# A change to a kernel

A Trainium2 kernel in raw Bass. Each change is traced through the code before it is run; then its result is given, and at the end why.

## The inputs

From the reference program:

~~~python
kernel_name = 'mk_gnn_resnorm_d4_gnn_r16_92e58b'
~~~

The reference program's inputs, by name, type and shape:

~~~text
x: float32 [12500, 64]
src: int32 [400000]
dst: int32 [400000]
edge_type_2: int32 [400000]
edge_weight: float32 [400000]
edge_weight_n2: float32 [400000]
L0_gnn_relation_emb: float32 [2, 64]
L0_gnn_att_w: float32 [128, 1]
L0_gnn_att_b: float32 [1]
L0_gnn_W_w: float32 [64, 64]
L0_gnn_W_b: float32 [64]
L1_gnn_W: float32 [64, 64]
L1_gnn_b: float32 [64]
~~~

## The kernel

This version passes the check below. Parts that the changes do not touch are left out, as marked.

~~~python
import concourse.bass as bass
from concourse import mybir
from concourse.alu_op_type import AluOpType as ALU
from contextlib import ExitStack
F32, I32, I16, BF16 = mybir.dt.float32, mybir.dt.int32, mybir.dt.int16, mybir.dt.bfloat16
ACT = mybir.ActivationFunctionType
AX = mybir.AxisListType
ds = bass.ds
P = 128
N, F, E = 12500, 64, 400000
C = E // P
GC = 5
NG = C // GC
Q = 125
CQ = C // Q
HQ = CQ // GC
GE = GC * P
T = (N + P - 1) // P
NP = T * P
LAST = N - (T - 1) * P
BT_ = 7
NB = T // BT_
BACK = [(0, 4), (4, BT_)]
BN = BT_ * P
KEYS = 2 * NP
ROWS = KEYS + P
EPS = 1e-5
NTAB = 3
XW = F + 1
C6 = 1350
CD = 1400
NT = (C - CD) // GC
G0 = CD // GC
D = 6
DT = 5 * T
DX = D * T
BX = 8
WD = 64
WC = 94
FAR = 65536.0
NOWHERE = 1048576.0
R = 6
OHR = 3
BR = 10
PSD = 4
FZ = 14
C0 = 1200
G00 = C0 // GC
NT0 = NG - G00
MSGS = 2
IDXS = 4
PARTS = [(0, 200, (5,), 4), (200, 300, (3, 2), 4), (300, 500, (2, 2, 1), 4), (500, 700, (1, 1, 1, 1, 1), 3),
         (700, 1050, (1, 1, 1, 1, 1), 4), (1050, C6, (1, 1, 1, 1, 1), 5),
         (C6, CD, (1, 1, 1, 1, 1), D)]
BLOCKS = [(g + sum(parts[:i]), k) for a, b, parts, _ in PARTS for g in range(a, b, GC) for i, k in enumerate(parts)]
NBLK = len(BLOCKS)
BLOCK_OF = [b for b, (_, k) in enumerate(BLOCKS) for _ in range(k)]
def rows_of(c):
    return next((d for _, b, _, d in PARTS if c < b), WD)
ROWS_OF = [rows_of(c) for c, _ in BLOCKS]
def hot_after(b):
    c = BLOCKS[b][0] + BLOCKS[b][1] - 1
    if c >= C6:
        return BLOCK_OF[max(c - BX, C6 - 1)]
    return BLOCK_OF[c - BR] if c >= BR else -1
NB0 = BLOCK_OF[C0 - 1] + 1
def segments(blocks_n, width, slack):
    first, base = [], None
    for b in range(blocks_n):
        at = N * (BLOCKS[b][0] / C) ** 2
        if base is None or at - base > width - D - slack:
            first.append(b)
            base = at
    return first + [blocks_n], [s for s, (a, z) in enumerate(zip(first, first[1:] + [blocks_n])) for _ in range(a, z)]
SEGS, SEG_OF = segments(NBLK, WC, 4)
NSEG = len(SEGS) - 1
SEGS0, SEG_OF0 = segments(NB0, WD, 5)
NS0 = len(SEGS0) - 1
def slots(seg_of, block_cost, zone_cost, zones_per, slots_n, first):
    blocks_n, segs_n = len(seg_of), seg_of[-1] + 1
    per = (sum(block_cost) + segs_n * zones_per * zone_cost) / (slots_n - 6 - first)
    blocks, zones = [0], [0]
    b = z = 0
    spent = 0.0
    for n in range(slots_n):
        due = per * (n + 1 - first)
        while spent < due and z < segs_n * zones_per and b and z < zones_per * (seg_of[b - 1] + 1) and \
                (b == blocks_n or seg_of[b] != seg_of[b - 1]) and b == blocks[-1]:
            z += 1
            spent += zone_cost
        while spent < due and b < blocks_n and (b == 0 or seg_of[b] == seg_of[b - 1] or
                                                (z == zones_per * seg_of[b] and b == blocks[-1])):
            b += 1
            spent += block_cost[b - 1]
        blocks.append(b)
        zones.append(z)
    assert b == blocks_n and z == segs_n * zones_per
    return blocks, zones
def trailing_slots(block_cost, zone_cost):
    work = []
    for s_ in range(NSEG + 1):
        blocks = list(range(SEGS[s_], SEGS[s_ + 1])) if s_ < NSEG else []
        zones = [(max(len(blocks) // 5, 2) + z * len(blocks) * 7 // (10 * FZ), z) for z in range(FZ if s_ else 0)]
        for i, b in enumerate(blocks):
            work += [(zone_cost, False) for at, _ in zones if at == i] + [(block_cost[b], True)]
        work += [(zone_cost, False) for at, _ in zones if at >= len(blocks)]
    per = sum(cost for cost, _ in work) / (NT - 6)
    blocks, zones = [0], [0]
    i, spent = 0, 0.0
    for n in range(NT):
        b, z = blocks[-1], zones[-1]
        while i < len(work) and spent < per * (n + 1):
            cost, is_block = work[i]
            if not is_block and z % FZ == 0 and (zones[-1] < z or blocks[-1] < SEGS[z // FZ + 1]):
                break
            spent, i, b, z = spent + cost, i + 1, b + is_block, z + (not is_block)
        blocks.append(b)
        zones.append(z)
    assert blocks[-1] == NBLK and zones[-1] == NSEG * FZ
    for s_ in range(2, NSEG):
        freed = next(n for n in range(NT) if zones[n + 1] >= (s_ - 1) * FZ)
        assert freed < next(n for n in range(NT) if blocks[n + 1] > SEGS[s_])
    return blocks, zones
BLOCK_END, ZONE_END = trailing_slots(
    [max(0.17 * k * d, 0.12 * k * d + 0.14 * d + 0.2) for (_, k), d in zip(BLOCKS, ROWS_OF)], 1.5)
QD, QT = 170, 45
NQD, NQT = -(-CD // QD), -(-NT // QT)
def lists_in(per_layer, l, q):
    n = [2, 3, 3]
    return 16 * (sum(n[k] * len(range(q % 2, per_layer, 2)) for k in range(l)) + n[l] * (q // 2 + 1))
NU = -(-T // 4)
BLOCK0_END, ZONE0_END = slots(SEG_OF0, [0.13 * k * d + 0.24 * d for (_, k), d in zip(BLOCKS[:NB0], ROWS_OF)],
                              2.4, NU, NT0, 8)
def gathered(l, n):
    per_layer = (NT - n % R + R - 1) // R
    return (l * per_layer + n // R + 1) * 16 * GC
def padded(n):
    return -(-n // 8) * 8
ND, ND0, NTT = padded(NBLK), padded(NB0), padded(NT)
NCB = CD - C0
XB_AT = [min(n for n in range(NT0) if BLOCK0_END[n + 1] > SEGS0[s_]) for s_ in range(NS0)]
def landed(n):
    return [16 * (1 + len(range(k, n, NTAB))) for k in range(NTAB)]
def xw_loads(n):
    return 16 * sum(GC if G00 + m < G0 else 1 for m in range(n % 2, n + 1, 2))
SLICES = [(0, 28), (28, 56), (56, 84), (84, T)]
ACC_CLEARS = [(0, 8), (8, 12), (12, NB)]
def acc_cleared(l):
    return NB - 1 + len(ACC_CLEARS) * l
ZONES = [(2 * (z * (T // 2) // FZ), 2 * ((z + 1) * (T // 2) // FZ)) for z in range(FZ)]
def program(nc, x, src, dst, edge_type_2, edge_weight, edge_weight_n2, rel, att_w, att_b, W0, b0, W1, b1, out):
    ctx = ExitStack()
    with ctx:
        def sb(name, shape, dt=F32):
            return ctx.enter_context(nc.sbuf_tensor(name, shape, dt))
        def sem(name):
            return ctx.enter_context(nc.semaphore(name))
        tables = [nc.dram_tensor(f"table{k}", (ROWS, F), F32, kind="Internal").ap() for k in range(NTAB)]
        xt = [nc.dram_tensor(f"xt{l}", (NP, F), F32, kind="Internal").ap() for l in range(3)]
        key_rows = nc.dram_tensor("key_rows", (NG, GE), I16, kind="Internal").ap()
        cmin_d = nc.dram_tensor("cmin_d", (1, C), I32, kind="Internal").ap()
        base_d = nc.dram_tensor("base_d", (1, C), F32, kind="Internal").ap()
        bad_d = nc.dram_tensor("bad_d", (E,), F32, kind="Internal").ap()
        nbad_d = nc.dram_tensor("nbad_d", (1, 4 * NG), I32, kind="Internal").ap()
        nq_d = nc.dram_tensor("nq_d", (1, Q), F32, kind="Internal").ap()
        src_d, dst_d = (nc.dram_tensor(f"{n}_d", (P, C), F32, kind="Internal").ap() for n in ("src", "dst"))
        deg_d = nc.dram_tensor("deg_d", (1, NP), F32, kind="Internal").ap()
        w_d = nc.dram_tensor("w_d", (2, P, C), F32, kind="Internal").ap()
        AR = 11700
        mem = sb("mem", [P, AR + 2 * CQ * P + 4 * C])
        big = mem[:, AR:AR + 2 * CQ * P + 2 * C]
        src_i, dst_l = (mem[:, AR + 2 * CQ * P + k * C:AR + 2 * CQ * P + (k + 1) * C] for k in (2, 3))
        src_i = src_i.bitcast(I32)
        y = big[:, 0:2 * CQ * P]
        w1_c, w12_c = (big[:, 2 * CQ * P + k * C:2 * CQ * P + (k + 1) * C] for k in range(2))
        dinfo = sb("dinfo", [1, ND0 + 40 + padded(NCB)], I16)
        ginfo = sb("ginfo", [1, ND + NTT + 32], I32)
        xs = sb("xs", [P, T * XW])
        acc = sb("acc", [P, NP])
        arena = mem[:, 0:AR]
        key_f = arena[:, 0:C]
        same = arena[:, 3125:3765].bitcast(BF16)
        oh = arena[:, 3765:4085].bitcast(BF16)
        keyb = arena[:, 4085:4725].bitcast(I16)
        bts = arena[0:WD, 4725:4725 + GE]
        msg = arena[:, 5365:5365 + MSGS * GC * F]
        blk0 = arena[:, 6005:6005 + BR * DT // 2].bitcast(BF16)
        lo0 = arena[:, 8455:8455 + BR * P].bitcast(BF16)
        at_sb = [arena[:, 9735 + p * 512:9735 + (p + 1) * 512] for p in range(2)]
        xb = [arena[:, 10759 + p * P:10759 + (p + 1) * P] for p in range(2)]
        xw = [arena[0:WD, 11015 + p * GC * F:11015 + (p + 1) * GC * F] for p in range(2)]
        iota_i = arena[:, 9735:9735 + DT].bitcast(I32)
        zeros = arena[:, 8455:8455 + ROWS * F // P // 16]
        tsum = arena[:, 2910:2910 + BN]
        zb = [arena[:, at:at + BT_ * F] for at in (4702, 7390)]
        hb = [arena[:, at:at + BT_ * F] for at in (5150, 7838)]
        zT = [arena[0:F + 1, at:at + BN] for at in (3806, 6494)]
        GW = GC * XW
        gbuf = arena[:, 0:R * GW]
        OW = GC * WD
# ... lines 201 to 209 left out
        fix_oh = los[:, 0:P]
        fkey = arena[:, 5500:5500 + P // 2].bitcast(I16)
        fkcol = arena[:, 5564:5565].bitcast(I16)[:, 0:1]
        fkf = arena[:, 5565:5566]
        fsame = arena[:, 5600:5600 + P]
# ... lines 215 to 238 left out
        att = sb("att", [P, 2 * T])
        alone, no_deg = att[:, 0:T], att[:, T:2 * T]
        zatt = sb("zatt", [P, T])
        stat = sb("stat", [P, 3 * T])
        attw, relb = (stat[:, k * 2 * F:(k + 1) * 2 * F] for k in range(2))
        cmin = stat[0:Q, 256:256 + CQ].bitcast(I32)
        base_q = mem[0:Q, AR - 45:AR - 45 + CQ]
        nb_q = stat[0:Q, 282:282 + HQ]
        nq = stat[0:Q, 288:289]
        nb_i = mem[0:Q, AR - 20:AR - 20 + HQ * 4].bitcast(I32)
        wlim = sb("wlim", [Q, 1])
        epsc = sb("epsc", [P, 1])
        raw = [acc[0:Q, k * CQ * P:(k + 1) * CQ * P] for k in range(3)] + \
              [y[0:Q, k * CQ * P:(k + 1) * CQ * P] for k in range(2)]
        r_dst, r_src, r_key, r_w, r_w2 = raw
        key16 = acc[0:Q, 3 * CQ * P:3 * CQ * P + CQ * P // 2].bitcast(I16)
        cm_i = w1_c[0:1, :].bitcast(I32)
        cm_f = w12_c[0:1, :]
        brow = w1_c[0:1, :]
        bmin, segb, boff = (arena[0:1, 3125 + k * ND:3125 + k * ND + NBLK] for k in range(3))
        rows0 = 3125 + 3 * ND
        segb0, boff0 = (arena[0:1, rows0 + k * ND0:rows0 + k * ND0 + NB0] for k in range(2))
        beside = 8455 + zeros.shape[1]
        gmin = arena[0:1, beside:beside + NT]
        rows1 = beside + NTT
        sbase, sbase0 = arena[0:1, rows1:rows1 + NSEG], arena[0:1, rows1 + 32:rows1 + 32 + NS0]
        nq_row = w_in[0:1, 0:Q]
        assert NSEG <= 32 and NS0 <= 40 and rows0 + 2 * ND0 <= 8455 and rows1 + 32 + NS0 <= 9735
        STAGED = AR + 2 * CQ * P + 2 * NTAB * BN
        offs0_i, bases0_i, cbase_i = (
            dinfo[:, sum(m[:k]):sum(m[:k + 1])] for m in [(ND0, 40, padded(NCB))] for k in range(3))
        offs_i, cols_i, bases_i = (
            ginfo[:, sum(m[:k]):sum(m[:k + 1])] for m in [(ND, NTT, 32)] for k in range(3))
        si = y[:, 0:CD].bitcast(I32)
        badr = r_src
        kd = dst_l[:, 0:CD]
        nslo = src_i[:, 0:CD].bitcast(F32)
        nkt = key_f[:, 0:C0]
        DENSE_AT = 9730
        dense = [mem[:, DENSE_AT + p * WC * T:DENSE_AT + (p + 1) * WC * T] for p in range(2)]
        LISTS_AT = DENSE_AT + 2 * WC * T
        kd_q, nslo_q, wd_q, src_q, dst_q, wt_q = ([mem[:, at + p * n:at + (p + 1) * n] for p in range(2)] for n, at in (
            [(QD, LISTS_AT + 2 * k * QD) for k in range(3)] + [(QT * GC, LISTS_AT + 6 * QD + 2 * k * QT * GC) for k in range(3)]))
        assert LISTS_AT + 6 * (QD + QT * GC) <= AR + 2 * CQ * P + 4 * C
        win = big[:, 0:2 * WD * T]
        stage = [big[:, 2 * CQ * P + p * NTAB * BN:2 * CQ * P + (p + 1) * NTAB * BN] for p in range(2)]
        ps = ctx.enter_context(nc.psum_tensor("ps", [P, 4096], F32))
        BK = 512
        ps_bt = ps[0:WD, 0:GE]
        ps_m = ps[:, 2 * BK:2 * BK + GC * F]
        ps_pair = [ps[:, (3 + 2 * p) * BK:(5 + 2 * p) * BK] for p in range(2)]
        ps_tr0 = [ps[:, (3 + p) * BK:(4 + p) * BK] for p in range(2)]
# ... lines 291 to 296 left out
        iota_pairs = ps[:, 7 * BK:7 * BK + DT // 2].bitcast(I32)
        iota_p = ps[:, 7 * BK:7 * BK + DT // 2].bitcast(I16)
        ps_T = [ps[0:F + 1, 4 * p * BK:4 * p * BK + BN] for p in range(2)]
        ps_B = ps_O = [ps[:, (2 + p) * BK:(2 + p) * BK + BT_ * F] for p in range(2)]
# ... lines 301 to 305 left out
        key16_done, keyrow_w, list_done, tr_done, dch, zeros_done = (sem(n) for n in (
            "key16_done", "keyrow_w", "list_done", "tr_done", "dch", "zeros_done"))
# ... lines 308 to 314 left out
        scat = [sem(f"scat{k}") for k in range(NTAB)]
        blk0_done, lo0_done, lo0_step, blk0_sum, d0_add = (sem(n) for n in (
            "blk0_done", "lo0_done", "lo0_step", "blk0_sum", "d0_add"))
        at_ps, at_done, s_sum, s_add, cleared0, codes_done, xb_zero = (sem(n) for n in (
# ... lines 319 to 348 left out
        def wait_alone(eng, sem_, value):
            eng.wait_ge(sem_, value)
            if not isinstance(value, int):
                eng.sem_inc(passed, 1)
        class Row:
            def __init__(self, eng, nm, row, most, at_once=8):
                self.eng, self.row, self.most, self.at_once = eng, row, most, at_once
                self.values = ()
            def value(self, i):
                if i % self.at_once == 0:
                    self.values = ()
                    _, self.values = nc.values_load_multi_w_load_instructions(
                        self.row[:, i:i + self.at_once], engines=[self.eng.engine], min_val=0, max_val=self.most,
                        skip_runtime_bounds_check_because="the row is clamped to these bounds where it is made",
                        bass_reorder=False)
                return self.values[i % self.at_once]
        class Fix:
            def __init__(self, eng, nm):
                self.eng = eng
                self.r = [eng.alloc_register(f"{nm}{k}") for k in range(4)]
                self.n = eng.alloc_register(f"{nm}_n")
            def total(self):
                self.eng.load(self.r, tot_i[0:1, 0:4])
                return self.eng.snap(self.r[0], min_val=0, max_val=E)
            def group(self, g):
                self.eng.load(self.r, badg[:, ds(g * 4, 4)])
                return self.eng.snap(self.r[0], min_val=0, max_val=GE)
            def next(self):
                self.eng.reg_add(self.n, self.n, 1)
                return self.eng.snap(self.n, min_val=1, max_val=3 * C)
        x3 = xs[:, :].rearrange("p (j f) -> p j f", f=XW)
        x_of = [x3[:, :, 0:F]] + [xs[:, 0:T * F].rearrange("p (j f) -> p j f", f=F)] * 3
        def bc(ap, n, m):
            return ap.unsqueeze(2).to_broadcast([ap.shape[0], n, m])
        def columns(a):
            return a.rearrange("p (q t) -> p t q", t=CQ)
# ... lines 385 to 387 left out
        def ps_tr(b):
            return ps[:, (b % 4) * BK:(b % 4) * BK + 4 * Q].rearrange("p (t q) -> p t q", q=Q)
        def evacuated(b):
            return [(b + 1) // 2, b // 2]
        def evacuate(eng, copy, which, b0, b1):
            for b in range(b0, b1):
                if b % 2 == which:
                    a, t, n = batches[b]
                    eng.wait_ge(tr_done, b + 1)
                    copy(columns(lists[a][1][:, :])[:, t:t + n, :], ps_tr(b)[:, 0:n, :]).then_inc(ev[which], 1)
        win_x = win.rearrange("p (s x) -> p s x", s=T)
        @block.sync
        def _(sp):
            def rows(a):
                return a.rearrange("(q e) -> q e", q=Q)
            def load_list(to, a, done):
                for lo, hi in ((0, 112), (112, Q)):
                    sp.dma_start(to[lo:hi, :], rows(a)[lo:hi, :]).then_inc(done, 16)
# ... lines 406 to 426 left out
            for n in range(NT0):
# ... lines 428 to 431 left out
                sp.dma_start(keyb[:, n % 2 * GE:(n % 2 + 1) * GE],
                             key_rows[g:g + 1, :].to_broadcast([P, GE])).then_inc(keyb_in[n % 2], 16)
                if n >= 2:
                    sp.wait_ge(m_done, n - 1)
# ... lines 436 to 458 left out
                for s_ in range(NS0):
                    if n == XB_AT[s_]:
                        if s_ >= 2:
                            sp.wait_ge(s_sum, NU * (s_ - 1))
                        at = bases.value(s_)
                        for t in range(2):
# ... lines 465 to 469 left out
            with sp.If(fix.total() > 0):
                for k in range(NTAB):
                    sp.wait_ge(scat[k], landed(NT0 * GC)[k])
                sp.wait_ge(f0_free, 1)
                sp.dma_start(badg, nbad_d).then_inc(f0_row, 16)
# ... lines 475 to 490 left out
            for k in range(NTAB):
                sp.wait_ge(scat[k], landed(NT0 * GC)[k])
            sp.wait_ge(s_add, NU * NS0)
            sp.wait_ge(cleared0, NS0 * NU)
            def store(l, s_):
                lo, hi = SLICES[s_]
                sp.wait_ge(x_new, len(SLICES) * l + s_ + 1)
                whole = min(hi, T - 1) if l == 3 else hi
                to = out if l == 3 else xt[l]
                sp.dma_start(to[lo * P:whole * P, :].rearrange("(j p) f -> p j f", p=P),
                             x_of[l][:, lo:whole, :]).then_inc(x_out, 16)
# ... lines 502 to 510 left out
            def load_dense(l, q):
                a, z = q * QD, min((q + 1) * QD, CD)
                sp.dma_start(kd_q[q % 2][:, 0:z - a], dst_d[:, a:z]).then_inc(dl_in[q % 2], 16)
                sp.dma_start(nslo_q[q % 2][:, 0:z - a], src_d[:, a:z]).then_inc(dl_in[q % 2], 16)
                if l:
                    sp.dma_start(wd_q[q % 2][:, 0:z - a], w_d[l - 1, :, a:z]).then_inc(dl_in[q % 2], 16)
            def load_tail(l, q):
                a, z = CD + q * QT * GC, min(CD + (q + 1) * QT * GC, C)
                sp.dma_start(src_q[q % 2][:, 0:z - a], src_d[:, a:z]).then_inc(tl_in[q % 2], 16)
                sp.dma_start(dst_q[q % 2][:, 0:z - a], dst_d[:, a:z]).then_inc(tl_in[q % 2], 16)
                if l:
                    sp.dma_start(wt_q[q % 2][:, 0:z - a], w_d[l - 1, :, a:z]).then_inc(tl_in[q % 2], 16)
            def load_first(l):
                for q in range(2):
                    load_tail(l, q)
                    load_dense(l, q)
            def load_rest(l):
                free = [(QT * (q - 1), q, None) for q in range(2, NQT)]
                free += [(next(n for n in range(NT) if BLOCK_END[n + 1] > BLOCK_OF[QD * (q - 1) - 1]) + 1, None, q)
                         for q in range(2, NQD)]
                for _, qt, qd in sorted(free, key=lambda f: f[0]):
                    if qt is not None:
                        sp.wait_ge(agg_done[l], QT * (qt - 1))
                        load_tail(l, qt)
                    else:
                        sp.wait_ge(blk_sum[l], BLOCK_OF[QD * (qd - 1) - 1] + 1)
                        load_dense(l, qd)
# ... lines 538 to 540 left out
            def fixup(l):
                with sp.If(fix.total() > 0):
# ... lines 543 to 545 left out
                    with sp.Fori(0, NG) as g:
                        with sp.If(fix.group(g) > 0):
                            with sp.Fori(0, GC) as k:
# ... lines 549 to 552 left out
                                sp.dma_start(fbad[:, :], bad_d[ds(c * P, P)].rearrange("(p o) -> p o", o=1)).then_inc(fix_ld, 16)
                                sp.dma_start(fw[:, :], w_d[max(l - 1, 0), :, ds(c, 1)], allow_slow_non_contiguous=True).then_inc(fix_ld, 16)
                        sp.sem_inc(passed, 1)
                sp.sem_inc(passed, 1)
            for l in range(4):
                if 0 < l < 3:
                    sp.wait_ge(main_end, l)
                    if l == 1:
                        sp.dma_start(deg_d, acc[F:F + 1, 0:NP]).then_inc(row_w, 16)
                        sp.wait_ge(row_w, 48)
                        sp.dma_start(degs, deg_d.rearrange("o (t p) -> (o t) p", p=P)).then_inc(row_l, 16)
# ... lines 564 to 572 left out
        def _(pool):
# ... lines 574 to 605 left out
            with pool.If(fix.total() > 0):
                pool.wait_ge(f0_row, 16)
                pool.wait_ge(scat[0], landed(NT0 * GC)[0])
                pool.reg_mov(fix.n, 0)
                with pool.Fori(0, NG) as g:
# ... lines 611 to 638 left out
            def clear_acc(lo, hi):
                pool.memset(acc[:, lo * BN:hi * BN], 0.0).then_inc(acc_zero, 1)
            for b in range(NB):
                first, second, third = (stage[b % 2][:, k * BN:(k + 1) * BN] for k in range(NTAB))
# ... lines 643 to 646 left out
                if b == 0:
                    pool.memset(mem[:, DENSE_AT:AR], 0.0).then_inc(dense_zero, 1)
                if b == 1:
                    pool.memset(mem[:, STAGED:LISTS_AT], 0.0).then_inc(dense_zero, 1)
# ... lines 651 to 654 left out
            clear_acc(NB - 2, NB)
            pool.memset(mem[:, AR + T * F:STAGED], 0.0).then_inc(dense_zero, 1)
            for l in range(3):
                if l:
# ... lines 659 to 676 left out
        def _(act):
# ... lines 678 to 690 left out
            def codes(i):
                if i >= BR // GC:
                    act.wait_ge(blk0_sum, BLOCK_OF[(i - BR // GC) * GC + GC - 1] + 1)
                r = i * GC % BR
                for k in range(GC):
                    ins = act.activation(lo0[:, (r + k) * 2 * P:(r + k + 1) * 2 * P], iota2[:, :], ACT.Abs,
                                         bias=nkt[:, i * GC + k:i * GC + k + 1])
                ins.then_inc(lo0_step, 1)
                act.wait_ge(lo0_step, i + 1)
                at = lo0[:, r * 2 * P:(r + GC) * 2 * P]
                act.activation(at, at, ACT.Relu, bias=1.0, scale=-1.0).then_inc(lo0_done, 1)
            def codes_up_to(i, added):
                while i < C0 // GC and (i < BR // GC or BLOCK_OF[(i - BR // GC) * GC + GC - 1] < added):
                    codes(i)
                    i += 1
                return i
            def turned(u):
                act.wait_ge(at_ps, u + 1)
                if u >= 2:
                    act.wait_ge(s_sum, u - 1)
                w = min(4, T - u % NU * 4) * P
                act.copy(at_sb[u % 2][:, 0:w], ps_tr0[u % 2][:, 0:w]).then_inc(at_done, 1)
            def clear0(u):
                i = u % NU * 4
                at = win[:, i * P:min(i + 4, T) * P]
                act.copy(at, zero_c[:, :].to_broadcast([P, at.shape[1]])).then_inc(cleared0, 1)
# ... lines 717 to 742 left out
            def turned_sums(b):
                act.wait_ge(zt_ps[0], b + 1)
                if b >= 2:
                    act.wait_ge(b_done, b - 1)
                act.copy(zT[b % 2][0:F, :], ps_T[b % 2][0:F, :]).then_inc(zt_sb, 1)
            def tanh(b):
                act.wait_ge(b_done, b + 1)
                if b >= 2:
                    act.wait_ge(y_done, b - 1)
                act.activation(hb[b % 2], ps_B[b % 2], ACT.Tanh).then_inc(th_done, 1)
            def square(k, b):
                act.wait_ge(cen_done, k * NB + b + 1)
                if b >= 2:
                    act.wait_ge(var_done, k * NB + b - 1)
                act.activation(squares[k][b % 2], y[:, b * BT_ * F:(b + 1) * BT_ * F], ACT.Square).then_inc(sq_done, 1)
            def roots(k, b):
                for lo, hi in SLICES:
                    if b == hi // BT_ - 1:
                        act.wait_ge(var_done, k * NB + b + 1)
                        act.activation(stat[:, T + lo:T + hi], stat[:, T + lo:T + hi], ACT.Sqrt, bias=epsc[:, 0:1],
                                       scale=1.0 / F).then_inc(sd_done, 1)
# ... lines 764 to 771 left out
            def clear(zi, l):
                lo, hi = ZONES[zi % FZ]
                act.wait_ge(flush_done[l], zi + 1)
                act.copy(dense[zi // FZ % 2][:, lo * WC:hi * WC],
                         zero_c[:, :].to_broadcast([P, (hi - lo) * WC])).then_inc(cleared[l], 1)
            for l in range(3):
                weight = l > 0
                lo_l = los.bitcast(BF16) if l == 0 else los
                def codes(i, l=l, weight=weight, lo_l=lo_l):
# ... lines 781 to 791 left out
                    for k in range(GC):
                        ins = act.activation(lo_d[:, k * P:(k + 1) * P], iota_f[:, 0:P], ACT.Abs,
                                             bias=nslo_q[q % 2][:, c + k:c + k + 1])
                    ins.then_inc(lo_step, 1)
                    act.wait_ge(lo_step, at + 1)
                    if not weight:
# ... lines 798 to 802 left out
                    for k in range(GC):
                        ins = act.mul(lo_l[:, o + k * P:o + (k + 1) * P], lo_d[:, k * P:(k + 1) * P],
                                      wd_q[q % 2][:, c + k:c + k + 1])
                    ins.then_inc(lo_done[l], 1)
                i = 0
                for n in range(NT + 1):
# ... lines 809 to 819 left out
        def _(pe):
# ... lines 821 to 839 left out
            def block_sums0(b):
# ... lines 841 to 844 left out
                if b >= 2:
                    pe.wait_ge(d0_add, b - 1)
                if s_:
                    pe.wait_ge(s_add, NU * s_)
                w = ROWS_OF[b] * T
                for k in range(parts):
# ... lines 851 to 857 left out
            def turn(u):
                s_, i = u // NU, u % NU
                if i == 0:
                    pe.wait_ge(d0_add, SEGS0[s_ + 1])
                if u >= 2:
                    pe.wait_ge(at_done, u - 1)
                for k in range(min(4, T - 4 * i)):
                    last = pe.transpose(ps_tr0[u % 2][:, k * P:(k + 1) * P], win_x[:, 4 * i + k, :], ident[:, :])
                last.then_inc(at_ps, 1)
            def key_sums(u):
                s_, i = u // NU, u % NU
                pe.wait_ge(at_done, u + 1)
                if i == 0:
                    pe.wait_ge(xb_in[s_ % 2], (s_ // 2 + 1) * 32)
                if u >= 2:
                    pe.wait_ge(s_add, u - 1)
                w = min(4, T - 4 * i) * P
                pe.matmul(ps_s[u % 2][:, 0:w], xb[s_ % 2], at_sb[u % 2][:, 0:w], start=True, stop=True).then_inc(s_sum, 1)
# ... lines 876 to 913 left out
            def turn_sums(b):
                pe.wait_ge(z_done[0], b + 1)
                if b >= 2:
                    pe.wait_ge(zt_sb, b - 1)
                for k in range(BT_):
                    last = pe.transpose(ps_T[b % 2][0:F, k * P:(k + 1) * P], zb[b % 2][:, k * F:(k + 1) * F], ident[:, :])
                last.then_inc(zt_ps[0], 1)
            def times_w0(b):
                pe.wait_ge(zt_sb, b + 1)
                if b >= 2:
                    pe.wait_ge(th_done, b - 1)
                for k in range(BT_):
                    last = pe.matmul(ps_B[b % 2][:, k * F:(k + 1) * F], zT[b % 2][:, k * P:(k + 1) * P], w0T[:, :],
                                     start=True, stop=True)
                last.then_inc(b_done, 1)
            def turn_back(b, half):
                if b or half:
                    pe.wait_ge(back_used, 2 * b + half)
                lo, hi = BACK[half]
                for k in range(lo, hi):
                    t = b * BT_ + k
                    last = pe.transpose(ps_back[:, (k - lo) * P:(k - lo + 1) * P], acc[:, t * P:(t + 1) * P], ident[:, :])
                last.then_inc(back_ps, 1)
            pe.wait_ge(s_add, NU * NS0)
            turn_back(0, 0)
            for b in range(NB + 1):
# ... lines 940 to 962 left out
            for l in range(3):
                M = F + 1 if l == 0 else F
# ... lines 965 to 1025 left out
                def sums_out(b, l=l):
                    if b >= 2:
                        pe.wait_ge(o_used[l], b - 1)
                    for k in range(BT_):
                        at = acc[:, (b * BT_ + k) * P:(b * BT_ + k + 1) * P]
                        last = pe.matmul(ps_O[b % 2][:, k * F:(k + 1) * F], at, fold, start=True, stop=True)
                    last.then_inc(o_done[l], 1)
                def turn_own(b):
                    pe.wait_ge(z_done[1], b + 1)
                    if b >= 2:
                        pe.wait_ge(own_add, b - 1)
                    for k in range(BT_):
                        last = pe.transpose(ps_T[b % 2][:, k * P:(k + 1) * P], own[b % 2][:, k * XW:(k + 1) * XW], ident[:, :])
                    last.then_inc(zt_ps[1], 1)
                def times_w1(b, l=l):
                    pe.wait_ge(own_add, b + 1)
                    if b >= 2:
                        pe.wait_ge(o_used[l], b - 1)
                    for k in range(BT_):
                        t = b * BT_ + k
                        last = pe.matmul(ps_O[b % 2][:, k * F:(k + 1) * F], acc[0:F + 1, t * P:(t + 1) * P], w1T[:, :],
                                         start=True, stop=True)
                    last.then_inc(o_done[l], 1)
                if l == 0:
                    pe.wait_ge(row_l, 48)
                    pe.transpose(ps_dg, degs, ident[0:T, 0:T]).then_inc(deg_ps, 1)
                    for b in range(NB + 1):
                        if b < NB:
                            turn_own(b)
                        if b:
                            times_w1(b - 1)
                else:
                    for b in range(NB):
                        sums_out(b)
        @block.vector
        def _(dve):
            v = dve
            links = [0]
            def link(ins):
                links[0] += 1
                ins.then_inc(dch, 1)
                v.wait_ge(dch, links[0])
            v.memset(dinfo[:, :], 0)
            link(v.memset(ginfo[:, :], 0))
            v.wait_ge(ld_dst, 32)
            d1 = r_dst.bitcast(I32).rearrange("q (t e) -> q t e", t=CQ)
            v.tensor_reduce(cmin[:, :], d1, AX.X, ALU.min).then_inc(cmin_done, 1)
            v.wait_ge(ld_st, 64)
            link(v.scalar_tensor_tensor(r_key, r_src.bitcast(I32), 2.0, r_key.bitcast(I32), ALU.mult, ALU.add))
            link(v.tensor_copy(r_src, r_src.bitcast(I32)))
            v.sem_inc(list_done, 2)
            v.tensor_copy(key16, r_key).then_inc(key16_done, 1)
            def per_block(rows, c_view, each):
                b0 = 0
                for c0, c1, parts, _ in PARTS:
                    m = (c1 - c0) // GC
                    r3 = rows[:, b0:b0 + m * len(parts)].rearrange("o (g i) -> o g i", i=len(parts))
                    c3 = c_view[:, c0:c1].rearrange("o (g k) -> o g k", k=GC)
                    for i, k in enumerate(parts):
                        o = sum(parts[:i])
                        each(r3[:, :, i], c3[:, :, o:o + k], m, k)
                    b0 += m * len(parts)
            def least(row, cols, m, k):
                if k == 1:
                    v.tensor_copy(row, cols[:, :, 0])
                else:
                    v.tensor_reduce(row, cols, AX.X, ALU.min)
            def spread_row(row, cols, m, k):
                if k == 1:
                    v.tensor_copy(cols[:, :, 0], row)
                else:
                    v.tensor_copy(cols, bc(row, m, k))
            def spread_bases(row, to, bases, segs):
                for s_ in range(len(segs) - 1):
                    ins = v.tensor_copy(bases[:, s_:s_ + 1], row[:, segs[s_]:segs[s_] + 1])
                link(ins)
                link(v.tensor_scalar(bases, bases, float(N - (WC if segs is SEGS else WD)), None, ALU.min))
                for s_ in range(len(segs) - 1):
                    ins = v.tensor_copy(to[:, segs[s_]:segs[s_ + 1]],
                                        bases[:, s_:s_ + 1].to_broadcast([1, segs[s_ + 1] - segs[s_]]))
                link(ins)
            v.wait_ge(row_l, 16)
            link(v.tensor_copy(cm_f, cm_i))
# ... lines 1109 to 1111 left out
            spread_bases(bmin, segb, sbase, SEGS)
            spread_bases(bmin[:, 0:NB0], segb0, sbase0, SEGS0)
            link(v.tensor_tensor(boff, bmin, segb, ALU.subtract))
            link(v.tensor_scalar(boff, boff, 0.0, float(WC - D), ALU.max, ALU.min))
            link(v.tensor_tensor(bmin, boff, segb, ALU.add))
            b0 = bmin[:, 0:NB0]
# ... lines 1118 to 1131 left out
            v.wait_ge(base_done, 1)
            v.tensor_copy(cbase_i[:, 0:NCB], brow[:, C0:CD]).then_inc(rows_done, 1)
            v.wait_ge(const_done, 4)
            v.tensor_copy(iota_f[:, :], iota_i[:, 0:P])
# ... lines 1136 to 1159 left out
            def keys0(n):
# ... lines 1161 to 1163 left out
                for k in range(GC):
                    p = n % 2 * GC + k
                    c = (G00 + n) * GC + k
                    ins = v.scalar_tensor_tensor(same[:, p * P:(p + 1) * P], keyb[:, p * P:(p + 1) * P], key_f[:, c:c + 1],
                                                 lower[:, :], ALU.is_equal, ALU.mult, accum_out=rep[:, k:k + 1])
                ins.then_inc(rep_done, 1)
                c = (G00 + n) * GC
                kw = rows_of(c)
# ... lines 1172 to 1181 left out
                v.tensor_tensor(idx[:, o:o + GC], trash[:, :], key_f[:, (G00 + n) * GC:(G00 + n + 1) * GC],
                                ALU.max).then_inc(idx_done, 1)
                v.wait_ge(idx_done, n + 1)
            def row(ap, m):
                return ap.unsqueeze(1).to_broadcast([P, m, F])
            def dense_codes():
                link(v.tensor_copy(si[:, 0:C0], nkt))
                link(v.tensor_single_scalar(si[:, 0:C0], si[:, 0:C0], 2 * P - 1, ALU.bitwise_and))
                link(v.tensor_single_scalar(nkt, si[:, 0:C0], -1.0, ALU.mult))
                v.sem_inc(codes_done, 1)
            def dense_keys(lo, hi, room):
                rows = rows_of(lo)
                far, tmp = room[:, 0:hi - lo], room[:, hi - lo:2 * (hi - lo)].bitcast(I32)
                at = kd[:, lo:hi]
                link(v.tensor_single_scalar(far, at, 0.0, ALU.is_lt))
                link(v.scalar_tensor_tensor(far, at, float(rows), far, ALU.is_ge, ALU.max))
                link(v.scalar_tensor_tensor(at, far, NOWHERE, at, ALU.mult, ALU.add))
                link(v.tensor_single_scalar(tmp, src_i[:, lo:hi], P.bit_length() - 1, ALU.arith_shift_right))
                link(v.scalar_tensor_tensor(at, tmp, float(rows), at, ALU.mult, ALU.add))
                link(v.tensor_single_scalar(tmp, src_i[:, lo:hi], P - 1, ALU.bitwise_and))
                link(v.tensor_single_scalar(nslo[:, lo:hi], tmp, -1.0, ALU.mult))
            def dense_runs(lo, hi, most):
                cuts = sorted({lo, hi} | {c for _, c, _, _ in PARTS if lo < c < hi})
                return [(c, min(c + most, z)) for a, z in zip(cuts, cuts[1:]) for c in range(a, z, most)]
            def bad_marks():
                link(v.tensor_single_scalar(badr, r_dst, 0.0, ALU.is_lt))
                link(v.scalar_tensor_tensor(badr, r_dst, wlim[:, 0:1], badr, ALU.is_ge, ALU.max))
                v.sem_inc(bad_done, 1)
            def bad_counts():
                link(v.tensor_reduce(nb_q[:, :], badr.rearrange("q (h e) -> q h e", h=HQ), AX.X, ALU.add))
                v.tensor_reduce(nq[:, :], nb_q[:, :], AX.X, ALU.add)
                link(v.tensor_copy(nb_i[:, :].rearrange("q (h w) -> q h w", w=4)[:, :, 0], nb_q[:, :]))
                v.sem_inc(nb_done, 1)
            def bad_total():
                v.wait_ge(nq_l, 16)
                link(v.tensor_reduce(fdst[0:1, :], nq_row, AX.X, ALU.add))
                v.tensor_copy(tot_i[:, :], fdst[0:1, :].to_broadcast([1, 4])).then_inc(tot_done, 1)
            def scores():
                v.wait_ge(ld_c, 7 * 16)
                v.wait_ge(ld_x, 32)
                link(v.tensor_tensor(yv, xv, row(attw[:, 0:F], T), ALU.mult))
                v.tensor_reduce(zatt[:, :], yv, AX.X, ALU.add)
                link(v.tensor_tensor(relb[:, :].rearrange("p (t f) -> p t f", f=F),
                                     relb[:, :].rearrange("p (t f) -> p t f", f=F), row(attw[:, F:2 * F], 2), ALU.mult))
                link(v.tensor_reduce(relc[:, :], relb[:, :].rearrange("p (t f) -> p t f", f=F), AX.X, ALU.add))
                link(v.tensor_scalar(relc[:, :], relc[:, :], attb[:, 0:1], None, ALU.add))
                v.sem_inc(att_z, 1)
            def block_hots0(b):
                c, parts = BLOCKS[b]
                if c + parts > BR:
                    v.wait_ge(blk0_sum, BLOCK_OF[c + parts - 1 - BR] + 1)
                w = ROWS_OF[b] * T
                for k in range(parts):
                    r = (c + k) % BR
                    ins = v.tensor_scalar(blk0[:, r * DT:r * DT + w], iota_p[:, 0:w], kd[:, c + k:c + k + 1], None,
                                          ALU.is_equal)
                ins.then_inc(blk0_done, 1)
            def hots0_up_to(b, added):
                while b < NB0 and (BLOCKS[b][0] + BLOCKS[b][1] <= BR or
                                   BLOCK_OF[BLOCKS[b][0] + BLOCKS[b][1] - 1 - BR] < added):
                    block_hots0(b)
                    b += 1
                return b
            offs0 = Row(v, "dve_z", offs0_i, WD - D)
            win_t = win.rearrange("p (s t d) -> p t s d", s=T, t=2)
            def block_add0(b):
                s_ = SEG_OF0[b]
                if b == SEGS0[s_]:
                    v.wait_ge(cleared0, s_ * NU)
                rows = ROWS_OF[b]
                at = win_t[:, :, :, ds(offs0.value(b), rows)]
                if b:
                    v.wait_ge(d0_add, b)
                v.wait_ge(blk0_sum, b + 1)
                new = ps_pair[b % 2].rearrange("p (t c) -> p t c", t=2)[:, :, 0:rows * T]
                v.tensor_tensor(at, at, new.rearrange("p t (s d) -> p t s d", s=T), ALU.add).then_inc(d0_add, 1)
            def key_add(u):
                s_, i = u // NU, u % NU
                w = min(4, T - 4 * i) * P
                at = acc[:, i * 4 * P:i * 4 * P + w]
                if s_ == 0 and i == 0:
                    v.wait_ge(bad_w, 32)
                    v.wait_ge(keyrow_w, 16)
                if s_:
                    v.wait_ge(s_add, u - NU + 1)
                v.wait_ge(s_sum, u + 1)
                if s_ == 0:
                    v.tensor_copy(at, ps_s[u % 2][:, 0:w]).then_inc(s_add, 1)
                else:
                    v.tensor_tensor(at, at, ps_s[u % 2][:, 0:w], ALU.add).then_inc(s_add, 1)
            yv = y[:, 0:T * F].rearrange("p (j f) -> p j f", f=F)
            xv = x_of[0]
            keys0(0)
            hot = 0
            for n in range(NT0):
                if n + 1 < NT0:
                    keys0(n + 1)
                if n == 0:
# ... lines 1280 to 1307 left out
                for b in range(BLOCK0_END[n], BLOCK0_END[n + 1]):
                    block_add0(b)
                    hot = hots0_up_to(hot, b + 1)
            v.wait_ge(msg_done, NT0)
            v.sem_inc(f0_free, 1)
            fix = Fix(v, "dve_f")
# ... lines 1314 to 1360 left out
            def tanh_plus_x(b):
                v.wait_ge(th_done, b + 1)
                v.tensor_tensor(yv[:, b * BT_:(b + 1) * BT_, :], hb[b % 2].rearrange("p (j f) -> p j f", f=F),
                                xv[:, b * BT_:(b + 1) * BT_, :], ALU.add).then_inc(y_done, 1)
                v.wait_ge(y_done, b + 1)
            mean, var, rstd = (stat[:, i * T:(i + 1) * T] for i in range(3))
            def centre(k, b):
                t = slice(b * BT_, (b + 1) * BT_)
                link(v.tensor_reduce(mean[:, t], yv[:, t, :], AX.X, ALU.add))
                v.scalar_tensor_tensor(yv[:, t, :], bc(mean[:, t], BT_, F), -1.0 / F, yv[:, t, :], ALU.mult,
                                       ALU.add).then_inc(cen_done, 1)
            def spread(k, b):
                v.wait_ge(sq_done, k * NB + b + 1)
                v.tensor_reduce(var[:, b * BT_:(b + 1) * BT_], squares[k][b % 2].rearrange("p (j f) -> p j f", f=F),
                                AX.X, ALU.add).then_inc(var_done, 1)
            def scales(k, b):
                for i, (lo, hi) in enumerate(SLICES):
                    if b == hi // BT_ - 1:
                        v.wait_ge(sd_done, k * len(SLICES) + i + 1)
                        link(v.reciprocal(rstd[:, lo:hi], var[:, lo:hi]))
                        v.tensor_tensor(x_of[k][:, lo:hi, :], yv[:, lo:hi, :], bc(rstd[:, lo:hi], hi - lo, F),
                                        ALU.mult).then_inc(x_new, 1)
# ... lines 1383 to 1430 left out
            for l in range(3):
                M = F + 1 if l == 0 else F
# ... lines 1433 to 1438 left out
                def tail_oh(n):
                    q = (n % OHR) * OW
                    return ohr[:, q:q + OW].rearrange("p (k d) -> p k d", k=GC)
                def tail_hots(n, l=l):
                    if n >= OHR:
                        v.wait_ge(agg_done[l], n - OHR + 1)
                    q, c = n // QT, n % QT * GC
                    if c == 0:
                        v.wait_ge(tl_in[q % 2], lists_in(NQT, l, q))
                    v.tensor_tensor(tail_oh(n), iota_p[:, 0:WD].unsqueeze(1).to_broadcast([P, GC, WD]),
                                    bc(dst_q[q % 2][:, c:c + GC], GC, WD),
                                    ALU.is_equal).then_inc(oh_plain if l else oh_done[l], 1)
                def tail_weights(n, l=l):
                    if l == 0:
                        return
                    q, c = n // QT, n % QT * GC
                    v.wait_ge(oh_plain, (l - 1) * NT + n + 1)
                    v.tensor_tensor(tail_oh(n), tail_oh(n), bc(wt_q[q % 2][:, c:c + GC], GC, WD),
                                    ALU.mult).then_inc(oh_done[l], 1)
                def block_hots(b, l=l, blk_l=blk_l):
# ... lines 1459 to 1472 left out
                    for k in range(parts):
                        r = (c + k) % BR
                        ins = v.tensor_scalar(blk_l[:, r * DT:r * DT + w], iota_p[:, 0:w], kd_q[q % 2][:, at + k:at + k + 1], None,
                                              ALU.is_equal)
                    ins.then_inc(blk_done[l], 1)
                def block_add(b, l=l):
                    s_ = SEG_OF[b]
# ... lines 1480 to 1491 left out
                    if b:
                        ins._wait_ge(d_add[l], b)
                    ins.then_inc(d_add[l], 1)
                def flush_add(s_, added, l=l, M=M):
                    base = bases.value(s_)
                    at = acc[0:M, ds(base, WC)]
                    v.wait_ge(flush_done[l], (s_ + 1) * FZ)
                    if l:
                        up = acc[F:2 * F, ds(base, WC)]
                        v.tensor_tensor(up, up, ps_f[F:2 * F, WC:2 * WC], ALU.add)._wait_ge(acc_add[l], added)
                    v.tensor_tensor(at, at, ps_f[0:M, 0:WC], ALU.add)._wait_ge(acc_add[l], added).then_inc(f_add[l], 1)
                def tail_add(n, flushed, l=l, M=M):
                    col = cols.value(n)
# ... lines 1505 to 1508 left out
                    if l:
                        up = acc[F:2 * F, ds(col, WD)]
                        ins = v.tensor_tensor(up, up, ps_w[n % 2][F:2 * F, WD:2 * WD], ALU.add)
                        if n:
                            ins._wait_ge(acc_add[l], n)
                    ins = v.tensor_tensor(at, at, ps_w[n % 2][0:M, 0:WD], ALU.add)
                    if n and l == 0:
                        ins._wait_ge(acc_add[l], n)
                    ins.then_inc(acc_add[l], 1)
                def hots_up_to(b, added):
                    while b < NBLK and hot_after(b) < added:
                        block_hots(b)
                        b += 1
                    return b
# ... lines 1523 to 1547 left out
                fixup(l, M)
                v.wait_ge(cleared[l], NSEG * FZ)
                v.drain()
                v.sem_inc(main_end, 1)
                def batch(a, b):
                    return a[:, b * BT_:(b + 1) * BT_, :]
                def plus_x(b, l=l):
                    v.wait_ge(o_done[l], b + 1)
                    v.tensor_tensor(batch(yv, b), ps_O[b % 2].rearrange("p (j f) -> p j f", f=F), batch(x_of[l], b),
                                    ALU.add).then_inc(o_used[l], 1)
                    v.wait_ge(o_used[l], b + 1)
                def own_rows(b):
                    if b >= 2:
                        v.wait_ge(zt_ps[1], b - 1)
                    o3 = own[b % 2].rearrange("p (j f) -> p j f", f=XW)
                    t = slice(b * BT_, (b + 1) * BT_)
                    v.tensor_copy(o3[:, :, F], no_deg[:, t])
                    v.tensor_tensor(o3[:, :, 0:F], batch(xv, b), bc(alone[:, t], BT_, F), ALU.mult).then_inc(z_done[1], 1)
                def add_own(b):
                    v.wait_ge(zt_ps[1], b + 1)
                    at = acc[0:F + 1, b * BN:(b + 1) * BN]
                    v.tensor_tensor(at, at, ps_T[b % 2], ALU.add).then_inc(own_add, 1)
# ... lines 1570 to 1592 left out
_INS = ["x", "src", "dst", "edge_type_2", "edge_weight", "edge_weight_n2", "L0_gnn_relation_emb", "L0_gnn_att_w",
        "L0_gnn_att_b", "L0_gnn_W_w", "L0_gnn_W_b", "L1_gnn_W", "L1_gnn_b"]
def kernel(**inputs):
# ... lines 1596 to 1601 left out
    for name in _INS:
        a = _np.ascontiguousarray(inputs[name])
        arrays[f"in_{name}_dram"] = a
        args.append(nc.dram_tensor(f"in_{name}_dram", a.shape, _mybir.dt.from_np(a.dtype), kind="ExternalInput").ap())
    args.append(nc.dram_tensor("out_0_dram", (N, F), F32, kind="ExternalOutput").ap())
# ... lines 1607 to 1610 left out
~~~

## The check

Each version is built for the chip and then run in the instruction-level simulator with its race detector on. The run must end, and the outputs must be finite and agree with the reference within bounds. A version can fail by a data race, a semaphore race, a deadlock, NaN or inf, wrong values, a read of memory that it has not written, or a refusal by the build. The simulator fills memory that was never written with NaN and refuses most reads of bytes that still belong to an earlier tile.

## Change 1, to the kernel above

~~~diff
--- before.py
+++ after.py
@@ -49,7 +49,7 @@
 NT0 = NG - G00
 MSGS = 2
 IDXS = 4
-PARTS = [(0, 200, (5,), 4), (200, 300, (3, 2), 4), (300, 500, (2, 2, 1), 4), (500, 700, (1, 1, 1, 1, 1), 3),
+PARTS = [(0, 250, (1, 1, 1, 1, 1), 2), (250, 320, (2, 2, 1), 3), (320, 700, (1, 1, 1, 1, 1), 3),
          (700, 1050, (1, 1, 1, 1, 1), 4), (1050, C6, (1, 1, 1, 1, 1), 5),
          (C6, CD, (1, 1, 1, 1, 1), D)]
 BLOCKS = [(g + sum(parts[:i]), k) for a, b, parts, _ in PARTS for g in range(a, b, GC) for i, k in enumerate(parts)]
@@ -122,7 +122,7 @@
         assert freed < next(n for n in range(NT) if blocks[n + 1] > SEGS[s_])
     return blocks, zones
 BLOCK_END, ZONE_END = trailing_slots(
-    [max(0.17 * k * d, 0.12 * k * d + 0.14 * d + 0.2) for (_, k), d in zip(BLOCKS, ROWS_OF)], 1.5)
+    [max(k * (0.24 + 0.18 * d), k * (0.19 + 0.1 * d) + 0.1 * d + 0.13) for (_, k), d in zip(BLOCKS, ROWS_OF)], 1.9)
 QD, QT = 170, 45
 NQD, NQT = -(-CD // QD), -(-NT // QT)
 def lists_in(per_layer, l, q):
@@ -130,7 +130,7 @@
     return 16 * (sum(n[k] * len(range(q % 2, per_layer, 2)) for k in range(l)) + n[l] * (q // 2 + 1))
 NU = -(-T // 4)
 BLOCK0_END, ZONE0_END = slots(SEG_OF0, [0.13 * k * d + 0.24 * d for (_, k), d in zip(BLOCKS[:NB0], ROWS_OF)],
-                              2.4, NU, NT0, 8)
+                              1.3, NU, NT0, 8)
 def gathered(l, n):
     per_layer = (NT - n % R + R - 1) // R
     return (l * per_layer + n // R + 1) * 16 * GC
@@ -173,7 +173,7 @@
         src_i = src_i.bitcast(I32)
         y = big[:, 0:2 * CQ * P]
         w1_c, w12_c = (big[:, 2 * CQ * P + k * C:2 * CQ * P + (k + 1) * C] for k in range(2))
-        dinfo = sb("dinfo", [1, ND0 + 40 + padded(NCB)], I16)
+        dinfo = sb("dinfo", [1, 40 + padded(NCB)], I16)
         ginfo = sb("ginfo", [1, ND + NTT + 32], I32)
         xs = sb("xs", [P, T * XW])
         acc = sb("acc", [P, NP])
@@ -257,16 +257,16 @@
         brow = w1_c[0:1, :]
         bmin, segb, boff = (arena[0:1, 3125 + k * ND:3125 + k * ND + NBLK] for k in range(3))
         rows0 = 3125 + 3 * ND
-        segb0, boff0 = (arena[0:1, rows0 + k * ND0:rows0 + k * ND0 + NB0] for k in range(2))
+        segb0, boff0 = arena[0:1, rows0:rows0 + NB0], acc[0:1, 11200:11200 + NB0]
         beside = 8455 + zeros.shape[1]
         gmin = arena[0:1, beside:beside + NT]
         rows1 = beside + NTT
         sbase, sbase0 = arena[0:1, rows1:rows1 + NSEG], arena[0:1, rows1 + 32:rows1 + 32 + NS0]
         nq_row = w_in[0:1, 0:Q]
-        assert NSEG <= 32 and NS0 <= 40 and rows0 + 2 * ND0 <= 8455 and rows1 + 32 + NS0 <= 9735
+        assert NSEG <= 32 and NS0 <= 40 and rows0 + ND0 <= 8455 and 11200 + ND0 <= NP and ND0 <= 2 * GE and rows1 + 32 + NS0 <= 9735
         STAGED = AR + 2 * CQ * P + 2 * NTAB * BN
-        offs0_i, bases0_i, cbase_i = (
-            dinfo[:, sum(m[:k]):sum(m[:k + 1])] for m in [(ND0, 40, padded(NCB))] for k in range(3))
+        offs0_i = arena[WD:WD + 1, 4725:4725 + ND0 // 2].bitcast(I16)
+        bases0_i, cbase_i = (dinfo[:, sum(m[:k]):sum(m[:k + 1])] for m in [(40, padded(NCB))] for k in range(2))
         offs_i, cols_i, bases_i = (
             ginfo[:, sum(m[:k]):sum(m[:k + 1])] for m in [(ND, NTT, 32)] for k in range(3))
         si = y[:, 0:CD].bitcast(I32)
@@ -1066,6 +1066,7 @@
                 ins.then_inc(dch, 1)
                 v.wait_ge(dch, links[0])
             v.memset(dinfo[:, :], 0)
+            v.memset(offs0_i, 0)
             link(v.memset(ginfo[:, :], 0))
             v.wait_ge(ld_dst, 32)
             d1 = r_dst.bitcast(I32).rearrange("q (t e) -> q t e", t=CQ)
@@ -1250,11 +1251,12 @@
                     v.wait_ge(cleared0, s_ * NU)
                 rows = ROWS_OF[b]
                 at = win_t[:, :, :, ds(offs0.value(b), rows)]
-                if b:
-                    v.wait_ge(d0_add, b)
                 v.wait_ge(blk0_sum, b + 1)
                 new = ps_pair[b % 2].rearrange("p (t c) -> p t c", t=2)[:, :, 0:rows * T]
-                v.tensor_tensor(at, at, new.rearrange("p t (s d) -> p t s d", s=T), ALU.add).then_inc(d0_add, 1)
+                ins = v.tensor_tensor(at, at, new.rearrange("p t (s d) -> p t s d", s=T), ALU.add)
+                if b:
+                    ins._wait_ge(d0_add, b)
+                ins.then_inc(d0_add, 1)
             def key_add(u):
                 s_, i = u // NU, u % NU
                 w = min(4, T - 4 * i) * P
~~~

### Trace

1. The diff, in order.
 - `PARTS`: columns 0 to 700 are split anew, into (0,250) single columns with 2 rows, (250,320) parts (2,2,1) with 3 rows, and (320,700) single columns with 3 rows. `BLOCKS`, `ROWS_OF`, `NBLK`, `NB0`, `SEGS` and `SEGS0` follow.
 - Cost models of `trailing_slots` and `slots`: `BLOCK_END`, `ZONE_END`, `BLOCK0_END`, `ZONE0_END` and `XB_AT` move.
 - `dinfo` loses its `ND0` part.
 - `boff0` moves to `acc[0:1, 11200:...]`, and `segb0` stays in the arena. The assert changes.
 - `offs0_i` moves to partition 64 of the arena, columns from 4725. `bases0_i` and `cbase_i` are cut from the start of `dinfo`.
 - A `memset` of `offs0_i` is added.
 - `block_add0`: the `d0_add` wait moves onto the add itself.

2. Counts. Columns 0–250 give 250 blocks, 14 groups of three give 42, and 320–1200 gives 880. So `NB0` = 1172 and `ND0` = 1176. Columns 1200–1400 add 200: `NBLK` = 1372, `ND` = 1376. The old counts were 40+40+120+700 = 900 (`ND0` 904) and 1100 (`ND` 1104).

3. Asserts and space. `rows0` = 3125 + 3·1376 = 7253, and 7253 + 1176 = 8429 ≤ 8455. 11200 + 1176 = 12376 ≤ `NP` = 12544. 1176 ≤ 1280. `zeros` has 788 columns, so `beside` = 9243, `rows1` = 9243 + 352 = 9595, and the last use is at most 9595+32+40 = 9667. First-phase segments span at least 53 rows of about 1843, so at most 35. Later ones span at least 84 of about 2509, so at most 30. `ginfo` grows by 272·4 = 1088 bytes and `dinfo` shrinks by 1808, so SBUF use falls.

4. Are the new row limits wide enough? The dst position is modelled as `N * (c / C) ** 2`. At column 250 the slope is 2·12500·250/3125² = 0.64 node per column, or about 200 edges per node. A column of 128 edges then crosses at most one node boundary, so 2 rows suffice. At 320 a node has about 156 edges. Two columns, 256 edges, would need two whole nodes inside to touch four nodes, and 312 exceeds 256, so 3 rows suffice. Columns 320–700 use 3 rows for one column, the limit already used at 500–700 where the slope is steeper. An edge outside its limit goes through `bad_marks` in any case.

5. `wlim` has one value per 25 columns, and 320 is no multiple of 25. Does q = 12, columns 300–324, get two limits? Both sides of 320 have 3 rows, so one value serves. 250 is 10·25. The line that fills `wlim` is not printed, but the limits do not conflict. `per_block` takes 250/5 = 50, 70/5 = 14 and 380/5 = 76 groups, all exact. `dense_runs` cuts at every part boundary, so `rows_of(lo)` is constant in a run.

6. Pieces of the lists: `QD` = 170 and its multiples are multiples of 5, so no block straddles two pieces. PSUM: `ps_pair` half is 512 columns and rows·T is at most 5·98 = 490 below C0; two rows use 196. No bank is crossed.

7. `slots`, run by hand. Block costs: 250·0.74 = 185, about 57 for 250–320, 380·1.11 = 422, 350·1.48 = 518, 150·1.85 = 278, in all about 1460. Zones: 35·25·1.3 = 1137. `NT0` = 385, so `per` is about 2597/371 = 7.0. The first due work is at n = 8. About 9 blocks fit in an early slot, about 4 in a middle one, and a run of 25 zones takes 4 to 5 slots. Dues are met about slot 378, leaving six slots for the stall at the last segment change. `spent < due` catches up inside a slot, so the final assert holds on this estimate. `trailing_slots` sums to about 1451 + 30·14·1.9 ≈ 2249, 6.6 per slot of 339, also with six in hand. The `freed` assert was not worked for each segment.

8. Can nine single blocks in one slot deadlock on the ten-column rings? After every add, `hot = hots0_up_to(hot, b + 1)` runs. It issues a block only if `BLOCK_OF[...-1-BR] < added`, so the `blk0_sum` wait inside `block_hots0` names a block already summed. `codes_up_to` has the same guard. A new segment's first block requires `z == zones_per * seg_of[b]`, and `turn` waits `d0_add >= SEGS0[s_+1]`, reached in an earlier slot because zones need `b == blocks[-1]`. `sp.wait_ge(s_sum, NU * (s_ - 1))` at `XB_AT` names zones due before that slot. No cycle appears; parts of `block_sums0` are left out.

9. `boff0` in `acc`. At that time `raw` covers columns 0:9600 and `key16` covers 9600 to 11200. `boff0` starts at 11200, disjoint. The next printed writer there is `key_add` (i = 21 reaches 11264) on VectorE itself, long after the linked setup. `clear_acc` belongs to a later phase. The closing order is VectorE's strict FIFO plus the `link` waits.

10. `offs0_i`: partition 64, fp32 columns 4725 to 4725+588 = 5313. `bts` has the same columns but only `arena[0:WD]`, partitions 0–63. `keyb` ends at 4725, `msg` starts at 5365. `bmin`, `segb` and `segb0` lie on partition 0. `zb` at 4702–5150 and `hb` at 5150–5598 do cross these bytes. Does either write while offsets are still read? They belong to the layer after the first pass: `turn_sums` comes after PE's wait on `s_add >= NU * NS0`, and `hb` waits `b_done` behind that chain. `zb` is produced when all `block_add0` calls, and so all register loads, have gone by. The final `s_add` depends on all `d0_add`, so late consumers are ordered.

11. Who writes `offs0_i` before the first load? The new `v.memset(offs0_i, 0)` covers all 1176 entries, padding included, so the 8-wide load at 1168 reads nothing unwritten. The conversion from `boff0` lies in left-out lines that use the same names. A one-partition copy from partition 0 to 64 has a quadrant-aligned start and a single input, so the Trainium skill's two-input quadrant hang does not arise. I16 at a 4-byte offset is aligned. The memset precedes the linked `ginfo` memset on the same FIFO, as does that of `dinfo`.

12. The moved wait: `ins._wait_ge(d0_add, b)` still holds the read-modify-write of `win` until add b−1 has finished, and `v.wait_ge(blk0_sum, b + 1)` still precedes it. Between them only register loads of `offs0_i` occur, and those do not depend on `win`. For b = 0 there is no earlier add. The instruction carries one wait and one increment. For b = 1 it waits for 1, for b = 1171 for 1171; only these adds raise `d0_add`.

13. Weighing: counts, asserts, banks and waits close. The riskiest access is `offs0_i` on arena partition 64, closed by `bts = arena[0:WD, ...]` and by `zb`/`hb` coming only after the first pass. The remaining doubt is unprinted arena users and the slot asserts. The forecast is that the version passes.

Verdict before the run: it passes the check (chance of passing: 79 in 100).

### Result

The version passed the check.

## Why change 1 passed

A near version failed with a data race:

~~~text
RaceCondition: Single-core race (core 0)
WRITE(mem) without proper synchronization with prior op WRITE(mem) which is Pool instruction #15, but this WRITE is only synchronized with Pool instructions through #4.
Prior Instruction I-6069 :  PL Memset out=[dt.float32@mem_set+10759:[[30600, 128], [1, 128]]] mode=Const constant=0  update:S[xb_zero]++1
Current Instruction I-104415 : DVE TensorTensor wait:S[dch]>=15 out=[dt.float32@mem_set+10240:[[30600, 1], [1, 1172]]] in=[dt.float32@mem_set+3125:[[30600, 1], [1, 1172]], dt.float32@mem_set+7253:[[30600, 1], [1, 1172]]] op=AluOpType.subtract  update:S[dch]++1
~~~

From that version to this one:

~~~diff
--- before.py
+++ after.py
@@ -131,5 +131,5 @@
 NU = -(-T // 4)
 BLOCK0_END, ZONE0_END = slots(SEG_OF0, [0.13 * k * d + 0.24 * d for (_, k), d in zip(BLOCKS[:NB0], ROWS_OF)],
-                              2.4, NU, NT0, 8)
+                              1.3, NU, NT0, 8)
 def gathered(l, n):
     per_layer = (NT - n % R + R - 1) // R
@@ -258,5 +258,5 @@
         bmin, segb, boff = (arena[0:1, 3125 + k * ND:3125 + k * ND + NBLK] for k in range(3))
         rows0 = 3125 + 3 * ND
-        segb0, boff0 = (arena[0:1, at:at + NB0] for at in (rows0, 10240))
+        segb0, boff0 = arena[0:1, rows0:rows0 + NB0], acc[0:1, 11200:11200 + NB0]
         beside = 8455 + zeros.shape[1]
         gmin = arena[0:1, beside:beside + NT]
@@ -264,5 +264,5 @@
         sbase, sbase0 = arena[0:1, rows1:rows1 + NSEG], arena[0:1, rows1 + 32:rows1 + 32 + NS0]
         nq_row = w_in[0:1, 0:Q]
-        assert NSEG <= 32 and NS0 <= 40 and rows0 + ND0 <= 8455 and 10240 + ND0 <= AR - 45 and ND0 <= 2 * GE and rows1 + 32 + NS0 <= 9735
+        assert NSEG <= 32 and NS0 <= 40 and rows0 + ND0 <= 8455 and 11200 + ND0 <= NP and ND0 <= 2 * GE and rows1 + 32 + NS0 <= 9735
         STAGED = AR + 2 * CQ * P + 2 * NTAB * BN
         offs0_i = arena[WD:WD + 1, 4725:4725 + ND0 // 2].bitcast(I16)
@@ -1252,9 +1252,10 @@
                 rows = ROWS_OF[b]
                 at = win_t[:, :, :, ds(offs0.value(b), rows)]
-                if b:
-                    v.wait_ge(d0_add, b)
                 v.wait_ge(blk0_sum, b + 1)
                 new = ps_pair[b % 2].rearrange("p (t c) -> p t c", t=2)[:, :, 0:rows * T]
-                v.tensor_tensor(at, at, new.rearrange("p t (s d) -> p t s d", s=T), ALU.add).then_inc(d0_add, 1)
+                ins = v.tensor_tensor(at, at, new.rearrange("p t (s d) -> p t s d", s=T), ALU.add)
+                if b:
+                    ins._wait_ge(d0_add, b)
+                ins.then_inc(d0_add, 1)
             def key_add(u):
                 s_, i = u // NU, u % NU
~~~

The place most easily broken is the scratch row `boff0`, which the larger `ND` and `ND0` push out of its old room: `rows0` is 3125 + 3·1376 = 7253, and two rows of 1176 would end at 9605, past 8455.

The near version put it at arena columns 10240 to 11411. The message shows the DVE subtract writing `mem_set+10240`, 1172 columns, against a Pool Memset at `mem_set+10759`, 128 columns, that updates `xb_zero`. Column 10759 is `xb[0]`, and DVE was synchronised with Pool only through instruction #4, while the Memset is #15. Nothing ordered the two writes.

This version has `acc[0:1, 11200:11200 + NB0]`. In the printed names, the `raw` lists in `acc` end at 3·25·128 = 9600 and `key16` covers 9600 to 11200, so the row starts where the staged lists end, and the assert `11200 + ND0 <= NP` holds (12376 against 12544). The next printed writer there is `key_add` on the same engine. The rule, from the message, is that two writes to the same bytes need an ordering.

The 1.3 zone cost and the moved `d0_add` wait also differ, but the message names neither. The simulator pass does not show chip behaviour; that is not run.

The trace in hindsight. Step 9 decided it: `boff0` starts where `key16` ends. Step 10 kept `offs0_i` off `bts`, which stops at partition 63.

False in step 12: "Between them only register loads of `offs0_i` occur". In `block_add0` the load, in `offs0.value(b)`, comes before `v.wait_ge(blk0_sum, b + 1)`; between that wait and the add only the view `new` is made. The verdict does not rest on it. Step 10 is right that `zb[0]` and `hb[0]` overlap columns 4725–5313.

Step 7 estimated the slot packing and left the `freed` assert unworked; the pass settles that the build accepts both. Steps 8 and 11 rested partly on left-out lines of `block_sums0` and of the conversion into `offs0_i`; the pass found no fault there. The quadrant remark in step 11 about an unseen copy is not settled for the chip.

To carry over. When a scratch row is moved because its old room is too small, list every buffer of every engine over the new columns, early memsets included, and find the wait that orders each one or show that the ranges do not meet.
